# Macaron block: mixture-of-experts half step, attention, second mixture-of-experts half step

A Trainium2 kernel in raw Bass, and a series of changes to it. Each change is traced through the code, then its result is given.

The kernel runs a top-2 expert feed-forward half step, self-attention, and a second expert half step over the same activations `x`. In each expert pass the router's choices become per-expert tile lists through rank matmuls and `token_list`; the pool queue gathers token rows and scatters results into `z_dram`, PE multiplies with high and low weight parts, and the vector and scalar engines add bias and apply the scaled relu. `x` and the split weights stay on chip, while routing, attention and expert buffers are overlaid in sibling `ExitStack` blocks. Each engine runs its own program. Named semaphores order every hand-over, including reuse of ring slots, PSUM banks and overlaid bytes.

## The inputs

The reference program's inputs, by name, type and shape:

~~~text
L0_attn_x: float32 [4, 256, 512]
L0_attn_Wqkv: float32 [512, 384]
L0_attn_bqkv: float32 [384]
L0_attn_Wo: float32 [128, 512]
L0_attn_bo: float32 [512]
L0_ffn_W_gate: float32 [512, 8]
L0_ffn_b_gate: float32 [8]
L0_ffn_W_e: float32 [8, 512, 512]
L0_ffn_b_e: float32 [8, 512]
~~~

## The kernel

This version passes the check below. Parts that the changes do not touch are left out, as marked.

~~~python
from contextlib import ExitStack
import concourse.bass as bass
from concourse import mybir
P = 128
ALU = mybir.AluOpType
ACT = mybir.ActivationFunctionType
F32 = mybir.dt.float32
F32R = mybir.dt.float32r
BF16 = mybir.dt.bfloat16
I32 = mybir.dt.int32
U32 = mybir.dt.uint32
AX_X = mybir.AxisListType.X
EPS = 1e-5
TOP_K = 2
def macaron_kernel(nc, x_in, w_qkv, b_qkv, w_o, b_o, w_gate, b_gate, w_e, b_e, out):
    B, S, H = x_in.shape
    E, _, HO = w_e.shape
    D = w_o.shape[0]
    T = B * S
    NT = T // P
    NC = H // P
    TB = S // P
    J = NT * TOP_K
    JB = TB * TOP_K
    NS = T * TOP_K // P + E - 1
    WE = NC * H
    SCALE = float(D) ** -0.5
    HALF_MEAN = 0.5 / TOP_K
    NO_PAIR = 2 * TOP_K * T
    NY = (NS - 1, NS - 2)
    JA = (NT - TB) * TOP_K
    NA = -(-(JA * P - E * (P - 1)) // P)
    OUT = 64
    Q = P // NC
# ... lines 35 to 38 left out
    with ExitStack() as ctx:
        def sb(name, shape, dt=F32, at=ctx):
            return at.enter_context(nc.sbuf_tensor(name, shape, dt))
        def psum(name, shape):
            return ctx.enter_context(nc.psum_tensor(name, shape, F32))
        def sem(name):
            return ctx.enter_context(nc.semaphore(name))
        xn_dram = [nc.dram_tensor(f"xn_dram{f}", [T, H], F32, kind="Internal") for f in range(2)]
        z_dram = [nc.dram_tensor(f"z_dram{f}", [TOP_K * T, H], F32, kind="Internal") for f in range(2)]
        XN = 4
        XG = 3
        YB = 3
        ZB = 2
        MR = 8
# ... lines 53 to 58 left out
        with ExitStack() as late:
            xg_late = sb("xg_late", [P, XG, H], at=late)
            xt_hi_late = sb("xt_hi_late", [P, 2, H], F32R, at=late)
        wqkv = sb("wqkv", [P, NC, 3 * D])
# ... lines 63 to 106 left out
        with ExitStack() as shared:
            xn = sb("xn", [P, XN, H], at=shared)
            xt_gate = sb("xt_gate", [P, NC, S], at=shared)
            with ExitStack() as part:
# ... lines 111 to 114 left out
                slot_t = sb("slot_t", [P, J], at=part)
                place_lo = sb("place_lo", [P, NS], at=part)
                in_tile = sb("in_tile", [P, J, NS], at=part)
                mark = sb("mark", [P, 2, J, NS], BF16, at=part)
                above = sb("above", [P, E, NT], at=part)
                passed = sb("passed", [1, NS, E], at=part)
                row_hot = sb("row_hot", [P, J, P], BF16, at=part)
                picked = sb("picked", [P, NT, TOP_K, E], at=part)
                used = sb("used", [1, TOP_K * YB, -(-NS // YB)], at=part)
                sent_f = sb("sent_f", [1, TOP_K * YB], at=part)
                yrow_late = sb("yrow_late", [P, H], at=part)
                eid_f = sb("eid_f", [1, NS], at=part)
                behind = sb("behind", [1, 1], at=part)
            with ExitStack() as part:
                xt_att = sb("xt_att", [P, NC, S], at=part)
                qk = sb("qk", [P, 2, S], at=part)
                v_ring = [sb(f"v{i}", [P, TB, D], at=part) for i in range(2)]
                prob = sb("prob", [P, TB, S], at=part)
                pt = sb("pt", [P, TB, S], at=part)
                ot = prob[:, 0, :]
                z_rows = sb("z_rows", [P, ZB, TOP_K, H], at=part)
            with ExitStack() as part:
                above_a = sb("above_a", [P, E, NT - 1], at=part)
                picked_a = sb("picked_a", [P, JA, 2, E], at=part)
                pair_a = sb("pair_a", [P, JA, 2], at=part)
                slot_a = sb("slot_a", [P, JA], at=part)
                out_a = sb("out_a", [P, JA], at=part)
                in_tile_a = sb("in_tile_a", [P, JA, NA], at=part)
                mark_a = sb("mark_a", [P, 2, JA, NA], BF16, at=part)
            with ExitStack() as part:
                xt_lo_late = sb("xt_lo_late", [P, 2, H], F32R, at=part)
                ypre_late = sb("ypre_late", [P, 2, H], at=part)
        with ExitStack() as shared:
            xg = sb("xg", [P, XG, H], at=shared)
            xt_hi = sb("xt_hi", [P, 2, H], F32R, at=shared)
            xt_lo = sb("xt_lo", [P, 2, H], F32R, at=shared)
            ypre = sb("ypre", [P, 2, H], at=shared)
            yrow = sb("yrow", [P, YB, H], at=shared)
        def xg_at(f, s):
            return (xg_late if f else xg)[:, s, :]
        def xt_hi_at(f, s):
            return (xt_hi_late if f else xt_hi)[:, s, :]
        def xt_lo_at(f, s):
            return (xt_lo_late if f else xt_lo)[:, s, :]
# ... lines 159 to 169 left out
        tp_ps = [psum(f"tp_ps{i}", [P, 512]) for i in range(2)]
        y0_ps = psum("y0_ps", [P, 512])
        qk_ps = psum("qk_ps", [P, 512])
        v_ps = psum("v_ps", [P, 512])
        sp_ps = psum("sp_ps", [P, 512])
        g_ps = psum("g_ps", [P, 512])
        rk_ps = psum("rk_ps", [P, 512])
        y_ps = [y0_ps, qk_ps]
        gate_ps = g_ps[:, 0:S]
        logit_ps = g_ps[:, S:S + TB * P].rearrange("p (t c q) -> p t c q", t=TB, c=NC)
        rank = rk_ps[:, 0:(NT + 1) * E].rearrange("p (t e) -> p t e", e=E)
        def wo_bank(b, q):
            return sp_ps if (b, q) == (B - 2, 1) else y_ps[q]
        def list_at(n, bank=g_ps):
            return bank[:, 0:2 * n].rearrange("p (a t) -> p a t", a=2)
        PE_CONSTS = 2
        CONSTS = 12 + YB
        ATT_LOADS = 5
# ... lines 188 to 208 left out
        logit_read = sem("logit_read")
        onehot_made = sem("onehot_made")
        rank_done = sem("rank_done")
        rank_read = sem("rank_read")
        in_tile_made = sem("in_tile_made")
        mark_made = sem("mark_made")
        row_made = sem("row_made")
        row_hot_made = sem("row_hot_made")
        list_done = sem("list_done")
        tok_made = sem("tok_made")
        eid_made = sem("eid_made")
        sent_made = sem("sent_made")
        first_issued = sem("first_issued")
        gathered = [sem(f"gathered{s}") for s in range(XG)]
        xt_made = sem("xt_made")
        exp_done = sem("exp_done")
        ypre_made = sem("ypre_made")
        yrow_made = sem("yrow_made")
        scattered = [sem(f"scattered{s}") for s in range(YB)]
        z_in = [sem(f"z_loaded{s}") for s in range(ZB)]
        z_half_in = [[sem(f"z_half_loaded{k}_{i}") for i in range(NT // 2)] for k in range(TOP_K)]
        lower_added = sem("lower_added")
        z_first = [[sem(f"z_first{i}_{k}") for k in range(TOP_K)] for i in range(TB)]
        x_ffn = sem("x_ffn")
        bo_added = sem("bo_added")
# ... lines 234 to 261 left out
        def xn_at(n):
            s = xn_slot(n)
            return xn[:, s, :] if s < XN else xn_more[:, s - XN, :]
        def last_in_slot(n):
            return next((m for m in range(n - 1, -1, -1) if xn_slot(m) == xn_slot(n)), None)
        def stores_from(s, upto):
            return sum(1 for n in range(upto) if xn_slot(n) == s and norms[n][0] != "att")
        LISTS = [(0, NS, J, g_ps), (0, NA, JA, v_ps), (NA, NS - NA, J, g_ps)]
        def marks(n):
            _, tiles, cols, _ = LISTS[n]
            if n == 1:
                return in_tile_a[:], mark_a[:]
            return in_tile[:, 0:cols, 0:tiles], mark[:, :, 0:cols, 0:tiles]
        WARM = [16, 0, 0]
        WARM_LATE = 11
        WARM_ATT = 14
        HI_AHEAD = 10
        LO_AHEAD = 5
        LO_IN_TILE = [2, 2, 2, 2, 1, 2]
        LOAD_AHEAD = 10
        assert LO_AHEAD + sum(LO_IN_TILE) == 2 * E
        def half(w, n):
            return w[:, n * (WE // 2):(n + 1) * (WE // 2)]
        def split_lo(eng, n, done):
            eng.wait_ge(hi_made, n + 1)
            eng.tensor_tensor(half(wlo, n), half(raw, n), half(whi, n).bitcast(F32),
                              ALU.subtract).then_inc(done, 1)
        HEADS, STEP = (E, NA), 6
        LOOPS = [(NS - 1 - h) // STEP for h in HEADS]
        REST = [h + n * STEP for h, n in zip(HEADS, LOOPS)]
# ... lines 292 to 295 left out
        def _(sp):
            def load_half(n):
                rows = w_e[n // 2].rearrange("(c p) h -> p c h", p=P)
                sp.dma_start(half(raw, n).rearrange("p (c h) -> p c h", h=H),
                             rows[:, NC // 2 * (n % 2):NC // 2 * (n % 2 + 1), :]
                             ).then_inc(raw_in[n], 16)
            def load_be(n):
                part = slice(n * E // 2, (n + 1) * E // 2)
                sp.dma_start(be_bc[:, n * E * H // 2:(n + 1) * E * H // 2],
                             b_e[part, :].rearrange("e h -> (e h)").partition_broadcast(P)
                             ).then_inc(be_in[n], 16)
            for i in range(NT):
                sp.dma_start(x[:, i, :], x_rows[i * P:(i + 1) * P, :]).then_inc(x_in_sem[i], 16)
            for n in range(E):
                load_half(n)
            for i in range(NT):
                sp.wait_ge(xn_made, i + 1)
                sp.dma_start(xn_dram[0][i * P:(i + 1) * P, :], xn_at(i)).then_inc(xn_stored[i], 16)
            load_be(0)
            for n in range(E, LOAD_AHEAD):
                load_half(n)
            for s in range(2):
                sp.wait_ge(gathered[s], 16)
            for n in range(LOAD_AHEAD, 2 * E):
                load_half(n)
            load_be(1)
            sp.wait_ge(exp_done, E + 1)
            sp.dma_start(wqkv[:], w_qkv.rearrange("(c p) n -> p c n", p=P)).then_inc(att_in, 16)
            sp.dma_start(wo[:], w_o).then_inc(att_in, 16)
            sp.dma_start(bqk[:], b_qkv[0:2 * D].rearrange("(j d) -> d j", j=2),
                         allow_slow_non_contiguous=True).then_inc(att_in, 16)
            sp.dma_start(bv_bc[:], b_qkv[2 * D:3 * D].partition_broadcast(P)).then_inc(att_in, 16)
            sp.dma_start(bo_bc[:], b_o.partition_broadcast(P)).then_inc(att_in, 16)
            def wait_scatters(f, k):
                if k == 0:
                    sp.wait_ge(sent_made, f + 1)
                least = (T if k == 0 else T * TOP_K) // P // YB
                counts = [sp.value_load(sent[0:1, k * YB + s:k * YB + s + 1], min_val=16 * least,
                                        max_val=16 * 2 * NS) for s in range(YB)]
                for s in range(YB):
                    sp.wait_ge(scattered[s], counts[s])
            def z_from(f, k):
                return z_dram[f].rearrange("(k t p) h -> k p t h", k=TOP_K, p=P)[k]
            for k in range(TOP_K):
                wait_scatters(0, k)
                for i in range(TB):
                    sp.dma_start(z_slot(i)[:, k, :], z_from(0, k)[:, i, :]).then_inc(z_first[i][k], 16)
            for i in range(TB, NT):
                sp.wait_ge(x_ffn, i - ZB + 1)
                sp.dma_start(z_slot(i), z_dram[0].rearrange("(k t p) h -> t p k h", k=TOP_K, p=P)[i]
                             ).then_inc(z_in[i % ZB], 16)
            for k in range(TOP_K):
                wait_scatters(1, k)
                for i in range(0, NT, 2):
                    if k == 0 and i == NT // 2:
                        for s in range(XG):
                            sp.wait_ge(gathered[s], 16 * 2 * slot_uses(XG, s))
                    sp.dma_start(z_half(k, i, 2), z_from(1, k)[:, i:i + 2, :]).then_inc(z_half_in[k][i // 2], 16)
            for i in range(NT):
                sp.wait_ge(x_ffn, NT + i + 1)
                sp.dma_start(out_rows[i * P:(i + 1) * P, :], x[:, i, :]).then_inc(out_stored, 16)
            for s in range(YB):
                sp.wait_ge(scattered[s], 16 * 2 * slot_uses(YB, s))
            sp.wait_ge(out_stored, 16 * NT)
        @block.gpsimd
        def _(pool):
# ... lines 362 to 405 left out
            def gather(f, t):
                if t >= XG:
                    pool.wait_ge(tp_full, use_no[(f"exp{f}", t - XG)] + 1)
                pool.indirect_dma_start(
                    out=xg_at(f, t % XG), out_offset=None, in_=xn_dram[f][0:T - S if f and t < NA else T, :],
                    in_offset=bass.IndirectOffsetOnAxis(ap=tok[:, t:t + 1], axis=0)
                ).then_inc(gathered[t % XG], 16)
            def scatter(f, t):
                pool.wait_ge(yrow_made, f * NS + t + 1)
                pool.indirect_dma_start(
                    out=z_dram[f][:, :], out_offset=bass.IndirectOffsetOnAxis(ap=place[:, t:t + 1], axis=0),
                    in_=yrow_at(f, t % YB), in_offset=None, bounds_check=TOP_K * T - 1, oob_is_err=False
                ).then_inc(scattered[t % YB], 16)
            def experts(f):
                def listed(n, upto):
                    pool.wait_ge(tok_made, n + 1)
                    for s in range(NT):
                        pool.wait_ge(xn_stored[s], 16 * stores_from(s, upto))
                if f:
                    pool.wait_ge(v_done, B)
                listed(f, norm_no[("g1", NT - TB)] if f else NT)
                for t in range(XG + 1):
                    if f and t == 2:
                        deviations("g1", B - 1)
                    gather(f, t)
                    if f == 0 and t == 1:
                        pool.memset(behind[:], 0.0).then_inc(first_issued, 1)
                if f:
                    for t in range(XG + 1, NA):
                        gather(f, t)
                    for t in range(XG - 1):
                        scatter(f, t)
                    listed(2, len(norms))
                    for t in range(NA, 2 * XG):
                        gather(f, t)
                for t in range(XG - 1 if f else 0, NS):
                    if t + XG + 1 < NS:
                        gather(f, t + XG + 1)
                    scatter(f, t)
            def add_bo(b):
                pool.wait_ge(xn_made, norm_no[("att", min(TB * (b + 2), NT) - 1)] + 1)
                for i in range(TB * b, TB * (b + 1)):
                    pool.tensor_tensor(x[:, i, :], x[:, i, :], bo_bc[:], ALU.add).then_inc(bo_added, 1)
            for b in range(B):
                deviations("g0", b)
            experts(0)
            pool.wait_ge(att_in, 16 * ATT_LOADS)
            deviations("att", 0)
# ... lines 454 to 465 left out
        def _(act):
# ... lines 467 to 478 left out
            def normalise(i):
                act.wait_ge(off_made, i // TB + 1)
                act.activation(xn_at(i), x[:, i, :], ACT.Identity, bias=off[:, i:i + 1],
                               scale=rstd[:, i:i + 1]).then_inc(xn_made, 1)
# ... lines 483 to 511 left out
            def experts(f):
                n0 = use_no[(f"exp{f}", 1)] - 1
                def hi_rows(t, full, done):
                    act.wait_ge(tp_full, full)
                    if done is not None:
                        act.wait_ge(exp_done, done)
                    act.activation(xt_hi_at(f, t % 2), tp_ps[(n0 + t) % 2][:], ACT.Copy
                                   ).then_inc(tp_copied, 1)
                def relu(t, made, sent):
                    if t < NY[f]:
                        act.wait_ge(ypre_made, made)
                    else:
                        act.wait_ge(exp_done, f * NS + t + 1)
                    if sent is not None:
                        act.wait_ge(scattered[t % YB], sent)
                    act.activation(yrow_at(f, t % YB), ypre_at(f, t % 2) if t < NY[f] else y_ps[t % 2][:], ACT.Relu,
                                   scale=HALF_MEAN).then_inc(yrow_made, 1)
                def sent(t):
                    return 16 * (f * slot_uses(YB, t % YB) + t // YB)
                def tile(t):
                    if t + 1 < NS:
                        hi_rows(t + 1, n0 + t + 2, f * NS + t or None)
                    if f and t == 0:
                        copy_logits(1, B - 1)
                    if f and t == 2:
                        mark_partition(2)
                    relu(t, f * NY[0] + t + 1, sent(t) or None)
                head, first = HEADS[f], 0 if f == 0 else 1
                hi_left = list(range(HI_AHEAD, 2 * E)) if f == 0 else []
                if f:
                    act.wait_ge(wo_done, TB * B)
                hi_rows(0, use_no[(f"exp{f}", 0)] + 1, None)
                if f:
                    copy_gate(1, B - 1)
                for t in range(head + first * STEP):
                    tile(t)
                    if hi_left:
                        split_hi(hi_left.pop(0))
                with act.Fori(first, LOOPS[f]) as r:
                    for j in range(STEP):
                        t = head + j
                        hi_rows(t + 1, r * STEP + (n0 + t + 2), r * STEP + (f * NS + t))
                        relu(t, r * STEP + (f * NY[0] + t + 1), r * (16 * STEP // YB) + sent(t))
                for t in range(REST[f], NS):
                    tile(t)
# ... lines 557 to 572 left out
            def copy_prob(b):
                act.wait_ge(pt_done, b + 1)
                if b:
                    act.wait_ge(ot_done, b)
                act.activation(pt[:].rearrange("p t s -> p (t s)"), sp_ps[:], ACT.Copy).then_inc(pt_copied, 1)
            def copy_ot(b):
                act.wait_ge(ot_done, b + 1)
                act.activation(ot, sp_ps[:, 0:S], ACT.Copy).then_inc(ot_copied, 1)
            his = list(range(HI_AHEAD))
            for i in range(TB):
# ... lines 583 to 630 left out
        def _(pe):
            def warm_up(n, bank=rk_ps):
                for _ in range(n):
                    pe.matmul(bank[:], ones[:], ones[:].unsqueeze(1).broadcast_to([P, 4, P]),
                              start=True, stop=True)
# ... lines 636 to 663 left out
            def count(f, b):
                pe.wait_ge(onehot_made, f * B + b + 1)
                if f == 0:
                    if b >= 2:
                        pe.wait_ge(rank_read, 2)
                elif b:
                    pe.wait_ge(rank_read, f * (B + 1) + b)
                elif f:
                    pe.wait_ge(rank_read, B + 1)
                if f and b == B - 1:
                    pe.wait_ge(rank_read, f * (B + 1) + b + 1)
                for i in range(TB * b, TB * (b + 1)):
                    for k in range(TOP_K):
                        pe.matmul(rank[:, i, :], before[:], onehot[:, i, k, :],
                                  start=(i == 0 and k == 0), stop=False, skip_group_check=True)
                        rest = onehot[:, i, k, :].unsqueeze(1).broadcast_to([P, NT - i, E])
                        last = pe.matmul(rank[:, i + 1:NT + 1, :], ones[:], rest,
                                         start=False, stop=(i == NT - 1 and k == TOP_K - 1),
                                         skip_group_check=True)
                last.then_inc(rank_done, 1)
            def token_list(n):
                _, tiles, cols, bank = LISTS[n]
                pe.wait_ge(mark_made, 2 * (n + 1))
                for j in range(cols):
                    if j % JB == 0:
                        pe.wait_ge(row_hot_made, ((n > 0) * J + j) // JB + 1)
                    last = pe.matmul(list_at(tiles, bank), row_hot[:, j, :], marks(n)[1][:, :, j, :],
                                     start=(j == 0), stop=(j == cols - 1))
                last.then_inc(list_done, 1)
                warm_up(WARM[n], sp_ps)
            def experts(f):
                n0 = use_no[(f"exp{f}", 1)] - 1
                def transposes(t, landed, free_sem, free):
                    pe.wait_ge(gathered[t % XG], landed)
                    pe.wait_ge(free_sem, free)
                    for c in range(NC):
                        last = pe.transpose(tp_ps[(n0 + t) % 2][:, c * P:(c + 1) * P],
                                            xg_at(f, t % XG)[:, c * P:(c + 1) * P], ident[:])
                    last.then_inc(tp_full, 1)
                def product(t, tile_no, copied, made, read, between=None, ahead=None):
                    e = pe.value_load(eid[0:1, bass.ds(tile_no, 1)], min_val=0, max_val=E - 1)
                    pe.wait_ge(tp_copied, copied)
                    if read is not None:
                        pe.wait_ge(ypre_made, read)
                    if f == 0 and t < E:
# ... lines 709 to 715 left out
                    for rows, w in ((hi, whi), (hi, wlo), (lo, whi)):
                        if rows is lo:
                            if between is not None:
                                between()
                            pe.wait_ge(xt_made, made)
                        if w is wlo and ahead is not None:
                            ahead()
                        for c in range(NC):
                            last = pe.matmul(y_ps[t % 2][:], rows[:, c * P:(c + 1) * P],
                                             w[:, bass.ds(e * WE + c * H, H)],
                                             start=(n == 0), stop=(rows is lo and c == NC - 1))
                            n += 1
                    last.then_inc(exp_done, 1)
                def landed(t):
                    return 16 * (f * slot_uses(XG, t % XG) + t // XG + 1)
                def next_transposes(t):
                    last = use_no[(f"exp{f}", t)] - 2
                    if t >= 2 and last in exp_uses:
                        transposes(t, landed(t), xt_made, exp_uses[last] + 1)
                    else:
                        transposes(t, landed(t), tp_copied, last + 1)
                def inside(t):
                    if f == 0 and t == 0:
                        next_transposes(1)
                    if f and t == 0:
                        transpose_xn("g1", B - 1)
                    if f and t == NA - 1:
                        next_transposes(t + 1)
                def inside_high(t):
                    if f and t == 1:
                        transpose_logits(1, B - 1)
                    if f and t == 3:
                        token_list(2)
                def tile(t):
                    if t and t + 1 < NS and not (f and t in (1, NA - 1)):
                        next_transposes(t + 1)
                    product(t, t, use_no[(f"exp{f}", t)] + 1, f * NS + t + 1,
                            f * NY[0] + t - 1 if f or t >= 2 else None, lambda: inside(t), lambda: inside_high(t))
                    if f and t == 0:
                        next_transposes(1)
                        gate(1, B - 1)
                    if f and t == 1:
                        count(1, B - 1)
                        next_transposes(2)
                next_transposes(0)
                warm_up(3, sp_ps if f else rk_ps)
                pe.wait_ge(eid_made, f + 1)
                for t in range(HEADS[f]):
                    tile(t)
                if f:
                    pe.wait_ge(eid_made, 3)
                with pe.Fori(0, LOOPS[f]) as r:
                    for j in range(STEP):
                        t = HEADS[f] + j
                        transposes(t + 1, r * (16 * STEP // XG) + landed(t + 1), xt_made,
                                   r * STEP + (f * NS + t))
                        product(t, r * STEP + t, r * STEP + (n0 + t + 1), r * STEP + (f * NS + t + 1),
                                r * STEP + (f * NY[0] + t - 1))
# ... lines 774 to 799 left out
            def scores(b):
# ... lines 801 to 805 left out
                for q in range(TB):
                    last = pe.matmul(sp_ps[:, q * S:(q + 1) * S], qk[:, 0, q * P:(q + 1) * P],
                                     qk[:, 1, :], start=True, stop=True)
                last.then_inc(score_done, 1)
            def transpose_prob(b):
                pe.wait_ge(prob_made, TB * (b + 1))
                for k in range(TB):
                    for q in range(TB):
                        last = pe.transpose(sp_ps[:, k * S + q * P:k * S + (q + 1) * P],
                                            prob[:, q, k * P:(k + 1) * P], ident[:])
                last.then_inc(pt_done, 1)
            def mix_v(b):
                pe.wait_ge(pt_copied, b + 1)
                pe.wait_ge(v_made, b + 1)
                for k in range(TB):
                    last = pe.matmul(sp_ps[:, 0:S], v_ring[b % 2][:, k, :], pt[:, k, :],
                                     start=(k == 0), stop=(k == TB - 1))
                last.then_inc(ot_done, 1)
            def project_out(b, between=None):
                pe.wait_ge(ot_copied, b + 1)
                pe.wait_ge(qk_copied, 2 * (b + 2 if b + 2 < B else b + 1))
                if b:
                    pe.wait_ge(x_att, TB * b)
                for q in range(TB):
                    if q and between is not None:
                        between()
                    pe.matmul(wo_bank(b, q)[:], ot[:, q * P:(q + 1) * P], wo[:], start=True, stop=True
                              ).then_inc(wo_done, 1)
            pe.wait_ge(const_made, PE_CONSTS)
            warm_up(12)
            for b in range(B):
                transpose_xn("g0", b)
                if b:
                    transpose_logits(0, b - 1)
                else:
                    warm_up(3)
                    pe.wait_ge(gate_in, 32)
                gate(0, b)
                warm_up(2, sp_ps)
                if b:
                    count(0, b - 1)
            transpose_logits(0, B - 1)
            warm_up(4, sp_ps)
            count(0, B - 1)
            warm_up(12, sp_ps)
            token_list(0)
            experts(0)
            pe.wait_ge(z_first[0][0], 16)
            warm_up(WARM_ATT)
            pe.wait_ge(att_in, 16 * ATT_LOADS)
            transpose_xn("att", 0)
            warm_up(2)
            project_qk(0)
            project_v(0)
            for b in range(B - 2):
# ... lines 861 to 866 left out
                if b:
                    transpose_xn("g1", b - 1)
                project_out(b)
            b = B - 1
            transpose_xn("att", b)
# ... lines 872 to 876 left out
            mix_v(b - 1)
            project_out(b - 1)
            transpose_xn("g1", b - 2)
            count(1, b - 3)
            project_qk(b, 0, 1)
            gate(1, b - 2)
            project_qk(b, 1, 2)
            transpose_logits(1, b - 2)
            transpose_xn("g1", b - 1)
            scores(b)
            count(1, b - 2)
            gate(1, b - 1)
            transpose_logits(1, b - 1)
            transpose_prob(b)
            warm_up(3, y0_ps)
            count(1, b - 1)
            mix_v(b)
            project_out(b, lambda: token_list(1))
            warm_up(WARM_LATE, sp_ps)
            experts(1)
        @block.vector
        def _(dve):
            steps = [0]
            def step(ins):
                steps[0] += 1
                ins.then_inc(dve_step, 1)
                return steps[0]
            def link(ins):
                dve.wait_ge(dve_step, step(ins))
            def moments(kind, b):
                n = norm_no[(kind, TB * b)]
                s = n % MR
                read = []
                for i in range(TB):
                    if kind == "g0":
                        dve.wait_ge(x_in_sem[TB * b + i], 16)
                    if (kind, b) == ("att", 0):
                        add_z(i)
                        dve.wait_ge(x_ffn, i + 1)
                    read.append(step(dve.bn_stats(stats[:, s + i, :], x[:, TB * b + i, :])))
                for i in range(TB):
                    dve.wait_ge(dve_step, read[i])
                    last = step(dve.bn_aggr(mv[:, s + i, :], stats[:, s + i, :]))
                dve.wait_ge(dve_step, last)
                if n >= MR:
                    dve.wait_ge(rstd_made, (n - MR) // TB + 1)
                dve.tensor_scalar(var_eps[:, s:s + TB], mv[:, s:s + TB, 1], EPS, None,
                                  ALU.add).then_inc(var_made, 1)
            def offsets(b):
# ... lines 926 to 930 left out
            def normalise(kind, b):
                for i in range(TB * b, TB * (b + 1)):
                    n = norm_no[(kind, i)]
                    s = n % MR
                    if last_in_slot(n) is not None:
                        dve.wait_ge(tp_full, use_no[norms[last_in_slot(n)]] + 1)
                        if stores_from(xn_slot(n), n):
                            dve.wait_ge(xn_stored[xn_slot(n)], 16 * stores_from(xn_slot(n), n))
                    dve.wait_ge(rstd_made, n // TB + 1)
                    dve.tensor_scalar(xn_at(n), x[:, i, :], mv[:, s, 0:1], rstd[:, s:s + 1],
                                      ALU.subtract, ALU.mult).then_inc(xn_made, 1)
            def choose(f, b):
                m = f * B + b
                dve.wait_ge(logit_done, m + 1)
                dve.tensor_reduce(logit[:], logit_ps[:, :, :, 0:E].rearrange("p t c e -> p t e c"), AX_X, ALU.add
                                  ).then_inc(logit_read, 1)
                dve.wait_ge(logit_read, m + 1)
                tops = [step(dve.max(top[:, i, :], logit[:, i, :])) for i in range(TB)]
                for i in range(TB):
                    dve.wait_ge(dve_step, tops[i])
                    last = step(dve.max_index(topi[:, TB * b + i, :], top[:, i, :], logit[:, i, :]))
                dve.wait_ge(dve_step, last)
                dve.tensor_tensor(onehot[:, TB * b:TB * (b + 1), :, :],
                                  iota_e[:].unsqueeze(1).unsqueeze(1).broadcast_to([P, TB, TOP_K, E]),
                                  topi[:, TB * b:TB * (b + 1), 0:TOP_K].unsqueeze(3).broadcast_to([P, TB, TOP_K, E]),
                                  ALU.is_equal).then_inc(onehot_made, 1)
            def places(b, n=1):
                tiles = slice(TB * b, TB * (b + n))
                for k in range(TOP_K):
                    placed = step(dve.tensor_tensor(place_at[:, tiles, k:k + 1], topi[:, tiles, k:k + 1],
                                                    topi[:, tiles, 1 - k:2 - k], ALU.is_gt))
                dve.wait_ge(dve_step, placed)
                step(dve.scalar_tensor_tensor(
                    out=place_at[:, tiles, :], in0=place_at[:, tiles, :], scalar=float(T),
                    in1=place_id[:, pair_columns(b, n)].rearrange("p (t k) -> p t k", k=TOP_K),
                    op0=ALU.mult, op1=ALU.add))
# ... lines 967 to 986 left out
            def split_rank(f, b, n=1):
                pick_rank(f, b, n)
                dve.wait_ge(rank_read, f * (B + 1) + b + n)
                link(sum_rank(b, n))
                link(rank_to_int(b, n))
                rank_row(b, n).then_inc(row_made, n)
                step(rank_tile(b, n))
            def row_hots(f, b, n=1):
                dve.wait_ge(row_made, f * B + b + n)
                dve.tensor_tensor(row_hot[:, pair_columns(b, n), :],
                                  iota_r[:].unsqueeze(1).broadcast_to([P, n * JB, P]),
                                  slot_r[:, pair_columns(b, n)].unsqueeze(2).broadcast_to([P, n * JB, P]),
                                  ALU.is_equal).then_inc(row_hot_made, n)
            def tile_experts(n):
                first, tiles, _, _ = LISTS[n]
                ends = bounds[0:1, 1, :] if n == 1 else incl[0:1, :]
                link(dve.tensor_tensor(passed[:, 0:tiles], iota_t[0:1, 0:tiles].unsqueeze(2).broadcast_to([1, tiles, E]),
                                       ends.unsqueeze(1).broadcast_to([1, tiles, E]), ALU.is_ge))
                link(dve.tensor_reduce(eid_f[:, first:first + tiles], passed[:, 0:tiles], AX_X, ALU.add))
                dve.tensor_scalar(eid[:, first:first + tiles], eid_f[:, first:first + tiles], float(E - 1), None,
                                  ALU.min).then_inc(eid_made, 1)
            def count_sent(f):
# ... lines 1009 to 1017 left out
                if f == 0:
                    dve.tensor_scalar(sent[:], sent_f[:], 16.0, None, ALU.mult).then_inc(sent_made, 1)
                else:
                    link(dve.tensor_scalar(sent_f[:], sent_f[:], 16.0, None, ALU.mult))
# ... lines 1022 to 1032 left out
            def tokens(n):
                first, tiles, _, bank = LISTS[n]
                part = slice(first, first + tiles)
                dve.wait_ge(list_done, n + 1)
                link(dve.tensor_scalar(place_lo[:, part], list_at(tiles, bank)[:, 0, :], float(NO_PAIR), None,
                                       ALU.add))
                link(dve.tensor_tensor(place[:, part], list_at(tiles, bank)[:, 1, :], place_lo[:, part], ALU.add))
                dve.tensor_single_scalar(tok[:, part], place[:, part], T - 1, ALU.bitwise_and
                                         ).then_inc(tok_made, 1)
# ... lines 1042 to 1094 left out
            def slots(f):
                link(dve.tensor_tensor(picked[:], onehot[:], excl[:].unsqueeze(1).unsqueeze(1)
                                       .broadcast_to([P, NT, TOP_K, E]), ALU.mult))
                link(dve.tensor_reduce(start_t[:], picked[:].rearrange("p t k e -> p (t k) e"), AX_X, ALU.add))
                link(dve.tensor_tensor(slot_t[:], start_t[:], rank_t[:], ALU.add))
                in_tiles(2 * f, slot_t[:])
                row_hots(f, B - (1 if f else 2), 1 if f else 2)
            def experts(f):
# ... lines 1103 to 1107 left out
                def bias(t, tile_no, done, used):
                    e = dve.value_load(eid[0:1, bass.ds(tile_no, 1)], min_val=0, max_val=E - 1)
                    dve.wait_ge(exp_done, done)
                    if used is not None:
                        dve.wait_ge(yrow_made, used)
                    dve.tensor_tensor(ypre_at(f, t % 2), y_ps[t % 2][:],
                                      be_bc[:, bass.ds(e * H, H)], ALU.add).then_inc(ypre_made, 1)
                halves = list(range(LO_AHEAD, 2 * E)) if f == 0 else []
                def tile(t):
                    if f and t == 1:
                        choose(1, B - 1)
                        places(B - 1)
                        tile_starts(1)
                    if f and t == 3:
# ... lines 1122 to 1125 left out
                    if t < NY[f]:
                        bias(t, t, f * NS + t + 1, f * NS + t - 1 if f or t >= 2 else None)
                    if f and t == 1:
                        slots(1)
# ... lines 1130 to 1136 left out
                for t in range(HEADS[f]):
                    if f == 0 and t % (E // 2) == 0:
                        dve.wait_ge(be_in[t // (E // 2)], 16)
                    tile(t)
                    if f and t == NA - 1:
                        dve.wait_ge(eid_made, 3)
                    if f == 0 and t == len(LO_IN_TILE):
# ... lines 1144 to 1178 left out
            split_lo(dve, 0, lo_made)
            choose(0, 1)
            split_lo(dve, 1, lo_made)
            split_rank(0, 0, 2)
            choose(0, 2)
            row_hots(0, 0, 2)
            choose(0, 3)
            places(0, B)
            tile_starts(0)
            slots(0)
            tokens(0)
            tile_experts(0)
            dve.wait_ge(first_issued, 1)
            for n in range(2, LO_AHEAD):
                split_lo(dve, n, lo_made)
            experts(0)
            for i in range(TB):
                dve.wait_ge(z_first[i][0], 16)
                link(dve.tensor_tensor(x[:, i, :], x[:, i, :], z_slot(i)[:, 0, :], ALU.add))
            moments("att", 0)
            normalise("att", 0)
            add_z_batch(1)
            moments("att", 1)
            normalise("att", 1)
            dve.wait_ge(att_in, 16 * ATT_LOADS)
# ... lines 1204 to 1206 left out
            def score_max(b):
                dve.wait_ge(score_done, b + 1)
                if b:
                    dve.wait_ge(prob_made, TB * b)
                link(dve.tensor_reduce(smax[:], sp_ps[:].rearrange("p (q k) -> p q k", q=TB), AX_X, ALU.max))
                dve.tensor_scalar(nmax[:], smax[:], -SCALE, None, ALU.mult).then_inc(nmax_made, 1)
            def invert_sums(b):
                dve.wait_ge(prob_made, TB * (b + 1))
                link(dve.reciprocal(pinv[:], psumrow[:]))
            def add_attention(b, first=0, end=TB):
                for q in range(first, end):
                    i = TB * b + q
                    dve.wait_ge(bo_added, i + 1)
                    dve.wait_ge(wo_done, i + 1)
                    dve.scalar_tensor_tensor(out=x[:, i, :], in0=wo_bank(b, q)[:], scalar=pinv[:, q:q + 1],
                                             in1=x[:, i, :], op0=ALU.mult, op1=ALU.add).then_inc(x_att, 1)
# ... lines 1223 to 1229 left out
                    normalise("g1", b - 1)
                moments("att", b + 2)
                add_bv(b + 1)
                normalise("att", b + 2)
                invert_sums(b)
                add_attention(b)
            b = B - 1
            score_max(b - 1)
            dve.wait_ge(x_att, TB * (b - 1))
            moments("g1", b - 2)
            add_bv(b)
            choose(1, b - 3)
            places(b - 3)
            normalise("g1", b - 2)
            invert_sums(b - 1)
            add_attention(b - 1)
            dve.wait_ge(x_att, TB * b)
            moments("g1", b - 1)
            split_rank(1, b - 3)
            normalise("g1", b - 1)
            row_hots(1, b - 3)
            choose(1, b - 2)
            places(b - 2)
            score_max(b)
            split_rank(1, b - 2)
            choose(1, b - 1)
            places(b - 1)
            slots_early()
            row_hots(1, b - 2, 2)
            invert_sums(b)
            add_attention(b, 0, 1)
            tokens(1)
            add_attention(b, 1)
            dve.wait_ge(x_att, TB * B)
            moments("g1", b)
            tile_experts(1)
            normalise("g1", b)
            leave_early()
            experts(1)
            for i in range(0, NT, 2):
                dve.wait_ge(z_half_in[0][i // 2], 16)
# ... lines 1271 to 1276 left out
_INS = ['L0_attn_x', 'L0_attn_Wqkv', 'L0_attn_bqkv', 'L0_attn_Wo', 'L0_attn_bo',
        'L0_ffn_W_gate', 'L0_ffn_b_gate', 'L0_ffn_W_e', 'L0_ffn_b_e']
def kernel(**inputs):
# ... lines 1280 to 1285 left out
    for name in _INS:
        a = _np.ascontiguousarray(inputs[name])
        arrays[f"in_{name}_dram"] = a
        args.append(nc.dram_tensor(f"in_{name}_dram", a.shape, _mybir.dt.from_np(a.dtype),
                                   kind="ExternalInput").ap())
    out = nc.dram_tensor("out_0_dram", inputs['L0_attn_x'].shape, _mybir.dt.float32,
# ... lines 1292 to 1296 left out
~~~

## The check

Each version is built for the chip and then run in the instruction-level simulator with its race detector on. The run must end, and the outputs must be finite and agree with the reference within bounds. A version can fail by a data race (a PSUM bank conflict among them), a semaphore race, a deadlock, NaN or inf, wrong values, a read of memory that it has not written, or a refusal by the build. The simulator fills memory that was never written with NaN and refuses most reads of bytes that still belong to an earlier tile.

## Change 1, to the kernel above

This one passes the check and is taken as given; some later changes start from it.

~~~diff
--- before.py
+++ after.py
@@ -319,7 +319,6 @@
             for n in range(LOAD_AHEAD, 2 * E):
                 load_half(n)
             load_be(1)
-            sp.wait_ge(exp_done, E + 1)
             sp.dma_start(wqkv[:], w_qkv.rearrange("(c p) n -> p c n", p=P)).then_inc(att_in, 16)
             sp.dma_start(wo[:], w_o).then_inc(att_in, 16)
             sp.dma_start(bqk[:], b_qkv[0:2 * D].rearrange("(j d) -> d j", j=2),
~~~

## Change 2, on top of change 1

~~~diff
--- before.py
+++ after.py
@@ -124,7 +124,6 @@
                 sent_f = sb("sent_f", [1, TOP_K * YB], at=part)
                 yrow_late = sb("yrow_late", [P, H], at=part)
                 eid_f = sb("eid_f", [1, NS], at=part)
-                behind = sb("behind", [1, 1], at=part)
             with ExitStack() as part:
                 xt_att = sb("xt_att", [P, NC, S], at=part)
                 qk = sb("qk", [P, 2, S], at=part)
@@ -218,7 +217,6 @@
         tok_made = sem("tok_made")
         eid_made = sem("eid_made")
         sent_made = sem("sent_made")
-        first_issued = sem("first_issued")
         gathered = [sem(f"gathered{s}") for s in range(XG)]
         xt_made = sem("xt_made")
         exp_done = sem("exp_done")
@@ -272,8 +270,7 @@
             if n == 1:
                 return in_tile_a[:], mark_a[:]
             return in_tile[:, 0:cols, 0:tiles], mark[:, :, 0:cols, 0:tiles]
-        WARM = [16, 0, 0]
-        WARM_LATE = 11
+        WARM = [16, 10, 0]
         WARM_ATT = 14
         HI_AHEAD = 10
         LO_AHEAD = 5
@@ -427,17 +424,15 @@
                     if f and t == 2:
                         deviations("g1", B - 1)
                     gather(f, t)
-                    if f == 0 and t == 1:
-                        pool.memset(behind[:], 0.0).then_inc(first_issued, 1)
                 if f:
                     for t in range(XG + 1, NA):
                         gather(f, t)
-                    for t in range(XG - 1):
+                    for t in range(XG):
                         scatter(f, t)
                     listed(2, len(norms))
-                    for t in range(NA, 2 * XG):
+                    for t in range(NA, 2 * XG + 1):
                         gather(f, t)
-                for t in range(XG - 1 if f else 0, NS):
+                for t in range(XG if f else 0, NS):
                     if t + XG + 1 < NS:
                         gather(f, t + XG + 1)
                     scatter(f, t)
@@ -757,7 +752,8 @@
                         count(1, B - 1)
                         next_transposes(2)
                 next_transposes(0)
-                warm_up(3, sp_ps if f else rk_ps)
+                if f == 0:
+                    warm_up(3)
                 pe.wait_ge(eid_made, f + 1)
                 for t in range(HEADS[f]):
                     tile(t)
@@ -820,14 +816,12 @@
                     last = pe.matmul(sp_ps[:, 0:S], v_ring[b % 2][:, k, :], pt[:, k, :],
                                      start=(k == 0), stop=(k == TB - 1))
                 last.then_inc(ot_done, 1)
-            def project_out(b, between=None):
+            def project_out(b):
                 pe.wait_ge(ot_copied, b + 1)
                 pe.wait_ge(qk_copied, 2 * (b + 2 if b + 2 < B else b + 1))
                 if b:
                     pe.wait_ge(x_att, TB * b)
                 for q in range(TB):
-                    if q and between is not None:
-                        between()
                     pe.matmul(wo_bank(b, q)[:], ot[:, q * P:(q + 1) * P], wo[:], start=True, stop=True
                               ).then_inc(wo_done, 1)
             pe.wait_ge(const_made, PE_CONSTS)
@@ -887,11 +881,10 @@
             gate(1, b - 1)
             transpose_logits(1, b - 1)
             transpose_prob(b)
-            warm_up(3, y0_ps)
             count(1, b - 1)
             mix_v(b)
-            project_out(b, lambda: token_list(1))
-            warm_up(WARM_LATE, sp_ps)
+            project_out(b)
+            token_list(1)
             experts(1)
         @block.vector
         def _(dve):
@@ -1187,7 +1180,6 @@
             slots(0)
             tokens(0)
             tile_experts(0)
-            dve.wait_ge(first_issued, 1)
             for n in range(2, LO_AHEAD):
                 split_lo(dve, n, lo_made)
             experts(0)
@@ -1238,7 +1230,6 @@
             moments("g1", b - 2)
             add_bv(b)
             choose(1, b - 3)
-            places(b - 3)
             normalise("g1", b - 2)
             invert_sums(b - 1)
             add_attention(b - 1)
@@ -1246,15 +1237,13 @@
             moments("g1", b - 1)
             split_rank(1, b - 3)
             normalise("g1", b - 1)
-            row_hots(1, b - 3)
             choose(1, b - 2)
-            places(b - 2)
             score_max(b)
             split_rank(1, b - 2)
+            row_hots(1, b - 3, 2)
             choose(1, b - 1)
-            places(b - 1)
             slots_early()
-            row_hots(1, b - 2, 2)
+            row_hots(1, b - 1)
             invert_sums(b)
             add_attention(b, 0, 1)
             tokens(1)
~~~

The change drops `first_issued`, `behind` and three second-pass `places` calls, regroups `row_hots`, runs `token_list(1)` after `project_out(b)`, and reorders `gather`, `scatter` and warm-up work. Two things are to be checked: whether `experts(1)` on the pool queue issues each tile once without a circular wait, and whether `place_at` matches the second pass's `topi` in all blocks when its marks are made.

On the pool queue with XG = 3, NA = 5 and NS = 23, the second pass gathers 0 to 3, then 4, scatters 0 to 2, runs `listed(2, len(norms))`, gathers 5 and 6, and then pairs gathers 7 to 22 with scatters 3 to 18 and ends with scatters 19 to 22. Each tile is issued once. Scatter 2 needs the `relu` of tile 2, whose inputs use gathers 0 to 3, all issued earlier, so no circle closes.

`places` puts a pair in the upper T rows when its expert id exceeds its partner's. `choose(1, ...)` rewrites `topi`, but the deleted calls were those for blocks 0, 1 and 2; of the second pass's printed calls only `places(B - 1)` remains. Tokens whose order flipped between passes keep swapped halves, so the higher expert's pair goes to the lower half.

`tile_experts` gives the tiles of each list rising expert ids, so that pair is scattered late. `wait_scatters(1, 0)` waits on counts of its own for the lower half, with a floor from T rather than T * `TOP_K`. The load through `z_half(0, 0, 2)` then reads rows of `z_dram[1]` that no scatter has yet written, which are NaN.

Verdict: it produces NaN or inf.

Result: the version produced NaN or inf.

~~~text
NonfiniteError: z_dram1 has 9728 nan elements, 7.421875%
~~~

## Change 3, on top of change 1

~~~diff
--- before.py
+++ after.py
@@ -124,7 +124,6 @@
                 sent_f = sb("sent_f", [1, TOP_K * YB], at=part)
                 yrow_late = sb("yrow_late", [P, H], at=part)
                 eid_f = sb("eid_f", [1, NS], at=part)
-                behind = sb("behind", [1, 1], at=part)
             with ExitStack() as part:
                 xt_att = sb("xt_att", [P, NC, S], at=part)
                 qk = sb("qk", [P, 2, S], at=part)
@@ -427,17 +426,15 @@
                     if f and t == 2:
                         deviations("g1", B - 1)
                     gather(f, t)
-                    if f == 0 and t == 1:
-                        pool.memset(behind[:], 0.0).then_inc(first_issued, 1)
                 if f:
                     for t in range(XG + 1, NA):
                         gather(f, t)
-                    for t in range(XG - 1):
+                    for t in range(XG):
                         scatter(f, t)
                     listed(2, len(norms))
-                    for t in range(NA, 2 * XG):
+                    for t in range(NA, 2 * XG + 1):
                         gather(f, t)
-                for t in range(XG - 1 if f else 0, NS):
+                for t in range(XG if f else 0, NS):
                     if t + XG + 1 < NS:
                         gather(f, t + XG + 1)
                     scatter(f, t)
@@ -757,7 +754,8 @@
                         count(1, B - 1)
                         next_transposes(2)
                 next_transposes(0)
-                warm_up(3, sp_ps if f else rk_ps)
+                if f == 0:
+                    warm_up(3)
                 pe.wait_ge(eid_made, f + 1)
                 for t in range(HEADS[f]):
                     tile(t)
@@ -820,14 +818,12 @@
                     last = pe.matmul(sp_ps[:, 0:S], v_ring[b % 2][:, k, :], pt[:, k, :],
                                      start=(k == 0), stop=(k == TB - 1))
                 last.then_inc(ot_done, 1)
-            def project_out(b, between=None):
+            def project_out(b):
                 pe.wait_ge(ot_copied, b + 1)
                 pe.wait_ge(qk_copied, 2 * (b + 2 if b + 2 < B else b + 1))
                 if b:
                     pe.wait_ge(x_att, TB * b)
                 for q in range(TB):
-                    if q and between is not None:
-                        between()
                     pe.matmul(wo_bank(b, q)[:], ot[:, q * P:(q + 1) * P], wo[:], start=True, stop=True
                               ).then_inc(wo_done, 1)
             pe.wait_ge(const_made, PE_CONSTS)
@@ -887,11 +883,10 @@
             gate(1, b - 1)
             transpose_logits(1, b - 1)
             transpose_prob(b)
-            warm_up(3, y0_ps)
             count(1, b - 1)
             mix_v(b)
-            project_out(b, lambda: token_list(1))
-            warm_up(WARM_LATE, sp_ps)
+            project_out(b)
+            token_list(1)
             experts(1)
         @block.vector
         def _(dve):
@@ -1187,7 +1182,6 @@
             slots(0)
             tokens(0)
             tile_experts(0)
-            dve.wait_ge(first_issued, 1)
             for n in range(2, LO_AHEAD):
                 split_lo(dve, n, lo_made)
             experts(0)
@@ -1246,15 +1240,15 @@
             moments("g1", b - 1)
             split_rank(1, b - 3)
             normalise("g1", b - 1)
-            row_hots(1, b - 3)
             choose(1, b - 2)
             places(b - 2)
             score_max(b)
             split_rank(1, b - 2)
+            row_hots(1, b - 3, 2)
             choose(1, b - 1)
             places(b - 1)
             slots_early()
-            row_hots(1, b - 2, 2)
+            row_hots(1, b - 1)
             invert_sums(b)
             add_attention(b, 0, 1)
             tokens(1)
~~~

The change removes `behind` and the `first_issued` handshake, moves `token_list(1)` after `project_out(b)`, regroups `row_hots`, drops several warm-ups and shifts one second-pass `scatter` ahead of `listed(2, len(norms))` and two gathers. Two things are to be checked: whether each `row_hots` call's `row_made` count is reached by earlier work, and whether the `scatter` of tile `XG - 1` can finish its `yrow_made` wait before `listed(2, len(norms))`.

`row_made` stands at 4 after the first pass, since `slots(0)` waits for 0 + 2 + 2. `split_rank(1, b - 3)` and `split_rank(1, b - 2)` add one each, and both precede `row_hots(1, b - 3, 2)`, which waits for 4 + 0 + 2 = 6. `row_hots(1, b - 1)` waits for 4 + 2 + 1 = 7, the same number that the replaced call asked for at the same spot behind `slots_early()`. `row_hot_made` then goes 4, 6, 7, and `token_list(1)` asks for 5, 6 and 7 over its 12 columns. All three are reached before the vector queue stops at `tokens(1)`.

The scatter of tile 2 waits for `yrow_made` at NS + 3. That row comes from PE's product of tile 2, which follows `next_transposes(3)`; gathers 0 to 4 are already issued. `listed(2, len(norms))` depends on `token_list(2)`, which PE reaches inside tile 3, and the first transposes that need a later gather are tile 5's, inside tile 4. Tile 2 therefore finishes without `listed`.

The `first_issued` wait and its increment leave together, so neither is stranded, and with the `memset` of `behind` gone no write is left for that wait to order.

Verdict: it passes the check.

Result: the version passed the check.

## Change 4, on top of change 3

~~~diff
--- before.py
+++ after.py
@@ -124,6 +124,7 @@
                 sent_f = sb("sent_f", [1, TOP_K * YB], at=part)
                 yrow_late = sb("yrow_late", [P, H], at=part)
                 eid_f = sb("eid_f", [1, NS], at=part)
+                behind = sb("behind", [1, 1], at=part)
             with ExitStack() as part:
                 xt_att = sb("xt_att", [P, NC, S], at=part)
                 qk = sb("qk", [P, 2, S], at=part)
@@ -217,7 +218,6 @@
         tok_made = sem("tok_made")
         eid_made = sem("eid_made")
         sent_made = sem("sent_made")
-        first_issued = sem("first_issued")
         gathered = [sem(f"gathered{s}") for s in range(XG)]
         xt_made = sem("xt_made")
         exp_done = sem("exp_done")
@@ -271,8 +271,7 @@
             if n == 1:
                 return in_tile_a[:], mark_a[:]
             return in_tile[:, 0:cols, 0:tiles], mark[:, :, 0:cols, 0:tiles]
-        WARM = [16, 0, 0]
-        WARM_LATE = 11
+        WARM = [16, 10, 0]
         WARM_ATT = 14
         HI_AHEAD = 10
         LO_AHEAD = 5
~~~

The change declares `behind` again, deletes the `first_issued` semaphore and `WARM_LATE`, and sets `WARM[1]` to 10. Two things are to be checked: whether no remaining instruction names `first_issued` or `WARM_LATE`, and whether every reader of `sp_ps` has finished before the ten warm-up matmuls that now follow `token_list(1)` write that bank.

The printed users of `first_issued` were the pool queue's `memset(behind[:], 0.0)` and `dve.wait_ge(first_issued, 1)`; both are absent from the version it starts from. `WARM_LATE` had one use, `warm_up(WARM_LATE, sp_ps)`, also absent. No printed name is left dangling. `behind` is declared last in its `part` stack and no instruction accesses it, so it moves no neighbour and adds no write.

`token_list(1)` now ends with `warm_up(10, sp_ps)`. It follows `project_out(b)` with b = 3. Earlier in PE's order, `transpose_prob(b)` waited for `prob_made` at 8 and `mix_v(b)` for `pt_copied` at 4, which `copy_prob` raises after reading `sp_ps`. `project_out(b)` waits for `ot_copied` at 4, raised by `copy_ot` after its read.

It also waits for `x_att` at 6, which includes the vector engine's read of `wo_bank(B - 2, 1)`, the one attention sum kept in `sp_ps`. The last block's sums lie in `y_ps`, and `tokens(1)` reads `v_ps`. The ten matmuls meet no reader.

Verdict: it passes the check.

Result: the version passed the check.

## Change 5, to the kernel above

~~~diff
--- before.py
+++ after.py
@@ -1188,7 +1188,6 @@
             slots(0)
             tokens(0)
             tile_experts(0)
-            dve.wait_ge(first_issued, 1)
             for n in range(2, LO_AHEAD):
                 split_lo(dve, n, lo_made)
             experts(0)
~~~

The change deletes the vector queue's wait on `first_issued` and leaves the pool queue's `memset` of `behind`, which increments it. Two things are to be checked: whether the remaining waits order that `memset` against every other access to the bytes `behind` shares with overlaid buffers, and whether the `split_lo` calls that follow are ordered by `hi_made` alone against other users of `raw`, `whi` and `wlo`.

`behind` and `z_rows` are declared in sibling `with ExitStack() as part` blocks inside one `shared` stack, so they can share bytes. The pool queue writes `behind` by `memset` after gather 1 and increments `first_issued`; the deleted line was the only printed wait on it. The `sp` queue writes `z_rows` through `sp.dma_start(z_slot(i)[:, k, :], ...)` behind `wait_scatters(0, k)`, that is, behind `sent_made` and `scattered[s]`.

`sent_made` comes from the vector queue, which no longer learns anything of the `memset`. `scattered[s]` counts data landed by indirect DMAs that were issued after it. The Trainium skill's GPSIMD Engine Reference says that completion of a Pool instruction gates only what waits on its semaphore, so a later issue proves nothing about the `memset`. Where they share bytes, the two writes are unordered.

The `split_lo` calls for n = 2, 3 and 4 wait for `hi_made` at 3, 4 and 5 and touch disjoint halves. Calls 0 and 1 always ran ahead of the deleted wait, and the `memset` touches none of `raw`, `whi` or `wlo`. That place holds, but the first leaves a data race between `behind` and `z_rows`.

Verdict: it fails with a data race.

Result: the version failed with a data race.

~~~text
RaceCondition: Single-core race (core 0)
WRITE(z_rows) without proper synchronization with prior op WRITE(behind) which is Pool instruction #32, but this WRITE is only synchronized with Pool instructions through #29. The current op is SDMA packets on HWDGE queue of SP (qSPDynamicHW) engines 0,1,2,3,4,5,6,7,8,9,10,11,12,13,14,15 (#42 on engine 0).
Prior Instruction I-322 :  PL Memset out=[dt.float32@behind_set:[[1, 1], [1, 1]]] mode=Const constant=0  update:S[first_issued]++1
Current Instruction I-166 :  SP DMACopy out=[dt.float32@z_rows_set+1536:[[2048, 128], [1, 512]]] in=[dt.float32@z_dram0_set+589824:[[512, 128], [1, 512]]] queue=qSPDynamicHW mode=Copy oob_is_err=True cce_op=AluOpType.bypass single_packet=False ant_dge_precooked=True  update:S[z_first1_1]+=16
~~~

## Change 6, on top of change 3

~~~diff
--- before.py
+++ after.py
@@ -217,7 +217,6 @@
         tok_made = sem("tok_made")
         eid_made = sem("eid_made")
         sent_made = sem("sent_made")
-        first_issued = sem("first_issued")
         gathered = [sem(f"gathered{s}") for s in range(XG)]
         xt_made = sem("xt_made")
         exp_done = sem("exp_done")
@@ -271,8 +270,7 @@
             if n == 1:
                 return in_tile_a[:], mark_a[:]
             return in_tile[:, 0:cols, 0:tiles], mark[:, :, 0:cols, 0:tiles]
-        WARM = [16, 0, 0]
-        WARM_LATE = 11
+        WARM = [16, 10, 0]
         WARM_ATT = 14
         HI_AHEAD = 10
         LO_AHEAD = 5
@@ -818,12 +816,14 @@
                     last = pe.matmul(sp_ps[:, 0:S], v_ring[b % 2][:, k, :], pt[:, k, :],
                                      start=(k == 0), stop=(k == TB - 1))
                 last.then_inc(ot_done, 1)
-            def project_out(b):
+            def project_out(b, between=None):
                 pe.wait_ge(ot_copied, b + 1)
                 pe.wait_ge(qk_copied, 2 * (b + 2 if b + 2 < B else b + 1))
                 if b:
                     pe.wait_ge(x_att, TB * b)
                 for q in range(TB):
+                    if q and between is not None:
+                        between()
                     pe.matmul(wo_bank(b, q)[:], ot[:, q * P:(q + 1) * P], wo[:], start=True, stop=True
                               ).then_inc(wo_done, 1)
             pe.wait_ge(const_made, PE_CONSTS)
~~~

The change deletes `first_issued` and `WARM_LATE`, sets `WARM[1]` to 10, and gives `project_out` an optional `between` callback again. Two things are to be checked: whether every `project_out` call leaves `token_list(1)` running exactly once, and whether `sp_ps` has no pending reader when the warm-up after `token_list(1)` writes it.

The printed `project_out` calls are `project_out(b)` in the block loop, `project_out(b - 1)`, and the last `project_out(b)`; each passes only the block. `between` is then `None`, and the test `if q and between is not None` never fires. `token_list(1)` stands as its own statement after the last call, so it runs once. It raises `list_done` from 1 to 2, the number that `tokens(1)` waits for.

`WARM[1]` = 10 makes that call end in `warm_up(10, sp_ps)`. Before it, `mix_v(b)` with b = 3 waited for `pt_copied` at 4, after `copy_prob` read the bank. `project_out(b)` waited for `ot_copied` at 4, after `copy_ot` read it, and for `x_att` at 6, after `add_attention` read the sum that `wo_bank` places there for block 2.

Block 3's own sums go to `y_ps`, and list 1 is read from `v_ps`, so nothing still needs `sp_ps`. The deleted `first_issued` and `WARM_LATE` had no printed use left in the version it starts from.

Verdict: it passes the check.

Result: the version passed the check.

## Change 7, on top of change 3

~~~diff
--- before.py
+++ after.py
@@ -217,7 +217,6 @@
         tok_made = sem("tok_made")
         eid_made = sem("eid_made")
         sent_made = sem("sent_made")
-        first_issued = sem("first_issued")
         gathered = [sem(f"gathered{s}") for s in range(XG)]
         xt_made = sem("xt_made")
         exp_done = sem("exp_done")
@@ -271,8 +270,7 @@
             if n == 1:
                 return in_tile_a[:], mark_a[:]
             return in_tile[:, 0:cols, 0:tiles], mark[:, :, 0:cols, 0:tiles]
-        WARM = [16, 0, 0]
-        WARM_LATE = 11
+        WARM = [16, 10, 0]
         WARM_ATT = 14
         HI_AHEAD = 10
         LO_AHEAD = 5
@@ -1244,11 +1242,10 @@
             places(b - 2)
             score_max(b)
             split_rank(1, b - 2)
-            row_hots(1, b - 3, 2)
             choose(1, b - 1)
             places(b - 1)
             slots_early()
-            row_hots(1, b - 1)
+            row_hots(1, b - 2, 2)
             invert_sums(b)
             add_attention(b, 0, 1)
             tokens(1)
~~~

The change deletes `first_issued` and `WARM_LATE`, sets `WARM[1]` to 10, and replaces two second-pass `row_hots` calls with one `row_hots(1, b - 2, 2)`. Two things are to be checked: whether `sp_ps` is free of readers when the warm-up after `token_list(1)` writes it, and whether `row_hot` and `row_hot_made` cover every block that `token_list(1)` consumes before `tokens(1)` waits on `list_done`.

`warm_up(10, sp_ps)` follows the matmuls of `token_list(1)`, which come after `project_out(b)` with b = 3. That call waits for `ot_copied` at 4 and `x_att` at 6, covering the reads by `copy_ot` and by `add_attention` of block 2's second sum; `mix_v(b)` waited for `pt_copied` at 4. The bank is free of readers.

The first pass leaves `row_hot_made` at 4. The only printed second-pass call ahead of `tokens(1)` is now `row_hots(1, b - 2, 2)`, which writes blocks 1 and 2 and raises it to 6. `token_list(1)` covers 12 columns, blocks 0 to 2, and its wait at `j` = 0 is for (16 + 0) // 4 + 1 = 5. It passes, and the matmul reads `row_hot[:, 0, :]`. Block 0 was last written in the first pass, and the sibling stack that holds `z_rows` is overlaid with it and has been written since. The read hits bytes that now belong to that stack.

A second fault waits at `j` = 8, which asks for 7: the next increment is in `slots(1)`, behind `tokens(1)`, which needs this list's `list_done`. The read at `j` = 0 comes first.

Verdict: it reads memory that it has not written, or goes out of bounds.

Result: the version read memory that it had not written, or went out of bounds.

~~~text
RuntimeError: Attempt to read data for sbuf tensor row_hot (id: 69) accessed memory that's potentially conflicting with
  - z_rows (line 41, 
~~~
